# A change to a kernel

A Trainium2 kernel in raw Bass. Each change is traced through the code before it is run; then its result is given, and at the end why.

## The inputs

From the reference program:

~~~python
kernel_name = 'mk_hybrid_d1_jaxref_r8_4ddf9f'
~~~

The reference program's inputs, by name, type and shape:

~~~text
L0_attn_a_x: float32 [8, 512, 128]
L0_attn_a_Wq: float32 [128, 128]
L0_attn_a_Wk: float32 [128, 128]
L0_attn_a_Wv: float32 [128, 128]
L0_attn_a_Wo: float32 [128, 128]
L0_attn_b_Wq: float32 [6, 128, 128]
L0_attn_b_bq: float32 [6, 128]
L0_attn_b_Wk: float32 [6, 128, 128]
L0_attn_b_bk: float32 [6, 128]
L0_attn_b_Wv: float32 [6, 128, 128]
L0_attn_b_bv: float32 [6, 128]
L0_attn_b_Wo: float32 [6, 128, 128]
L0_attn_b_bo: float32 [6, 128]
L0_attn_b_ln1_w: float32 [6, 128]
L0_attn_b_ln1_b: float32 [6, 128]
L0_attn_b_W1: float32 [6, 128, 512]
L0_attn_b_b1: float32 [6, 512]
L0_attn_b_W2: float32 [6, 512, 128]
L0_attn_b_b2: float32 [6, 128]
L0_attn_b_ln2_w: float32 [6, 128]
L0_attn_b_ln2_b: float32 [6, 128]
L0_attn_b_lnf_w: float32 [128]
L0_attn_b_lnf_b: float32 [128]
L0_ffn_w_gate: float32 [352, 128]
L0_ffn_w_up: float32 [352, 128]
L0_ffn_w_down: float32 [128, 352]
~~~

## The kernel

This version passes the check below. Parts that the changes do not touch are left out, as marked.

~~~python
from contextlib import ExitStack
import concourse.bass as bass
import numpy as np
from concourse import mybir
P = 128
F32 = mybir.dt.float32
F32R = mybir.dt.float32r
BF16 = mybir.dt.bfloat16
I32 = mybir.dt.int32
ALU = mybir.AluOpType
ACT = mybir.ActivationFunctionType
AX_X = mybir.AxisListType.X
BATCH, SEQ, D = 8, 512, 128
NT = SEQ // P
LAYERS, HEADS, DFF, INNER = 6, 16, 512, 352
HD = D // HEADS
ITEMS = LAYERS * BATCH
NCH = DFF // P
EPS_LN, EPS_ATTN = 1e-5, 1e-6
# ... lines 20 to 28 left out
SLOT = 32
# ... lines 30 to 45 left out
def constants():
# ... lines 47 to 55 left out
    for h in range(HEADS):
        g, s = divmod(h, GROUPS)
        for d in range(HD):
            for part in range(3):
                row = SLOT * s + HD * part + d
# ... lines 61 to 75 left out
class Sem:
    def __init__(self, handle, per, ahead):
        self.h, self.per, self.ahead = handle, per, ahead
    def now(self, t, k=None):
        return (t + self.ahead) * self.per + (self.per if k is None else k)
    def prev(self, t):
        return (t + self.ahead) * self.per
class Steps:
    def __init__(self, eng, handle):
        self.eng, self.h, self.base, self.it, self.n, self.k = eng, handle, 0, 0, 0, 0
    def enter(self, it, n):
        self.base += self.k
        self.it, self.n, self.k = it, n, 0
    def leave(self, times):
        assert self.k == self.n, (self.k, self.n)
        self.base += self.n * times
        self.it = self.n = self.k = 0
# ... lines 93 to 97 left out
def of_batch(tile, b):
    if isinstance(b, int):
        return tile[:, b, :]
    return tile[:, bass.ds(b, 1), :].rearrange("p o n -> p (o n)")
def tiles(ap):
    return ap.rearrange("p (t n) -> p t n", t=NT)
# ... lines 104 to 107 left out
def layers_kernel(nc, x, wq, wk, wv, wo, bwqkvo, bw1, bw2, bbias, bcols, brows, wgate, wup, wdown,
                  consts, out, stages="AFBG"):
    ctx = ExitStack()
    with ctx:
        def sb(name, shape, dt=F32):
            return ctx.enter_context(nc.sbuf_tensor(name, shape, dt))
        primed = []
        def sem(name, per=1, ahead=1):
            s = Sem(ctx.enter_context(nc.semaphore(name)), per, ahead)
            if ahead:
                primed.append(s)
            return s
        def plain(name):
            return ctx.enter_context(nc.semaphore(name))
        X = sb("X", [P, BATCH, SEQ])
        C = sb("C", [P, C_EXACT])
# ... lines 124 to 136 stand in the diff
        XSC = sb("XSC", [P, NT * XBLK])
        XIN = sb("XIN", [P, NT * XBLK])
        XF = sb("XF", [P, SEQ])
        PS = ctx.enter_context(nc.psum_tensor("PS", [P, 8, 512], F32))
# ... lines 141 to 144 left out
        prep = plain("prep")
# ... lines 146 to 153 stand in the diff
        wcopied = plain("wcopied")
        def stage_end(eng, n):
            eng.drain().then_inc(stage_done, 1)
            eng.wait_ge(stage_done, 5 * n)
        f = {
# ... lines 159 to 174 left out
            "added": sem("f_added"),
# ... lines 176 to 179 left out
        ROWS = sb("ROWS", [P, 4 * LAYERS + 2, P])
# ... lines 181 to 189 left out
        AXN = sb("AXN", [P, SEQ])
# ... lines 191 to 194 left out
        a = {
            "xn": sem("a_xn"),
# ... lines 197 to 210 left out
            "added": sem("a_added"),
# ... lines 212 to 236 left out
        KZ = shared("KZ", [P, GROUPS, GROUPS, SEQ], F32R)
        NMR = shared("NMR", [P, NT, P])
        PT = shared("PT", [P, GROUPS, PCOLS])
        VT = shared("VT", [P, NT, P])
        VX = shared("VX", [P, NT, HEADS, SLOT])
        OTS = shared("OTS", [P, SEQ])
# ... lines 243 to 248 stand in the diff
        HSC = shared("HSC", [P, NT * HBLK])
# ... lines 250 to 252 left out
        H = shared("H", [P, NT, INNER])
# ... lines 254 to 260 stand in the diff
        WQS = sb("WQS", [P, P])
        EXQ = sb("EXQ", [P, SEQ])
        EXK = sb("EXK", [P, SEQ])
        KT = sb("KT", [P, NT, P])
        QF = sb("QF", [P, SEQ])
# ... lines 266 to 269 left out
        OF = sb("OF", [P, SEQ])
        RES = sb("RES", [P, SEQ])
        RES2 = sb("RES2", [P, SEQ])
        XH1 = sb("XH1", [P, SEQ])
        XH2 = sb("XH2", [P, SEQ])
        X1F = sb("X1F", [P, SEQ])
# ... lines 276 to 285 stand in the diff
            "x_turned": sem("b_x_turned", 1, 3),
# ... lines 287 to 321 left out
            "x_out": sem("b_x_out", 1, BATCH + 3),
# ... lines 323 to 325 left out
        def dve_scales(step, src, n, scale, inverse):
            step(nc.vector.tensor_reduce(scale, blocks(src), AX_X, ALU.max, apply_absolute_value=True))
            step(nc.vector.tensor_scalar(scale, scale, 1.0 / 6.0, 1e-12, ALU.mult, ALU.max))
            step(nc.vector.reciprocal(inverse, scale))
            return nc.vector.tensor_scalar(inverse, inverse, JUST_BELOW_1, None, ALU.mult)
        def dve_round(step, src, power, rounded):
            step(nc.vector.tensor_scalar(power.bitcast(I32), src.bitcast(I32), EXP_BITS, None, ALU.bitwise_and))
# ... lines 333 to 351 stand in the diff
                dve.wait_ge(f["x_scaled"].h, f["x_scaled"].now(t))
                dve_round(step, XN[:], XP[:], XT[:]).then_inc(f["x_rounded"].h, 1)
# ... lines 354 to 369 left out
            def residual(b, t):
# ... lines 371 to 397 stand in the diff
                pool.wait_ge(f[name + "_scales"].h, f[name + "_scales"].now(t, k))
                times(buf, inverse, n).then_inc(f[name + "_scaled"].h, 1)
            def quant(name, t, k, dst, src, scale, n):
                pool.wait_ge(f[name + "_rounded"].h, f[name + "_rounded"].now(t, k))
                nc.gpsimd.tensor_tensor(blocks(dst), blocks(src), over_block(scale, n), ALU.mult) \
                    .then_inc(f[name + "_quant"].h, 1)
# ... lines 404 to 423 stand in the diff
                act.wait_ge(f["x_turned"].h, f["x_turned"].now(t))
                nc.scalar.activation(XF[:], bank(0), ACT.Copy).then_inc(f["x_feat"].h, 1)
            def silu(t, i):
                act.wait_ge(f["gated"].h, f["gated"].now(t - 1, i + 1))
                act.wait_ge(f["gate_up"].h, f["gate_up"].now(t, i + 1))
                nc.scalar.activation(SG[:, i, :], bank(1 + 2 * (i % 2), INNER), ACT.Silu).then_inc(f["silu"].h, 1)
            def h_feat(t, i):
                act.wait_ge(f["down"].h, f["down"].now(t - 1, i + 1))
                act.wait_ge(f["h_turned"].h, f["h_turned"].now(t, i + 1))
                last = CHUNKS[-1][1]
                nc.scalar.activation(HF[:, i, 0:2 * P], bank(5 + i % 2, 2 * P), ACT.Copy)
                nc.scalar.activation(HF[0:last, i, 2 * P:3 * P], PS[0:last, 5 + i % 2, 2 * P:3 * P], ACT.Copy) \
                    .then_inc(f["h_feat"].h, 1)
            def slot(t, after):
                silu(t, 2)
                silu(t, 3)
                h_feat(t, 0)
                h_feat(t, 1)
                if after:
                    x_feat(t + 1)
                    silu(t + 1, 0)
                    silu(t + 1, 1)
                h_feat(t, 2)
                h_feat(t, 3)
            x_feat(first)
            silu(first, 0)
            silu(first, 1)
            with act.Fori(0, BATCH - 1) as b:
                slot(b + first, True)
            slot(first + BATCH - 1, False)
        def ffn_pe(pe, first):
            def x_turned(t):
                pe.wait_ge(f["x_feat"].h, f["x_feat"].prev(t))
# ... lines 457 to 473 left out
            def down(t, i):
                pe.wait_ge(f["h_feat"].h, f["h_feat"].now(t, i + 1))
                if i == 0:
                    pe.wait_ge(f["added"].h, f["added"].prev(t))
# ... lines 478 to 481 left out
            def slot(t, after):
                gate_up(t, 2)
                gate_up(t, 3)
                h_turned(t, 0)
                h_turned(t, 1)
                down(t, 0)
                down(t, 1)
                if after:
                    x_turned(t + 1)
                    gate_up(t + 1, 0)
                    gate_up(t + 1, 1)
                h_turned(t, 2)
                h_turned(t, 3)
                down(t, 2)
                down(t, 3)
            x_turned(first)
            gate_up(first, 0)
            gate_up(first, 1)
# ... lines 500 to 522 stand in the diff
        NMR_ROWS = NMR[:].rearrange("p t (s r) -> p t s r", r=SLOT)
        def attn_sync(sync):
            def spread(u, g):
                sync.wait_ge(a["kx"].h, a["kx"].now(u))
                sync.sem_inc(held, 1)
# ... lines 528 to 537 left out
        def attn_batches(eng, body, step=None, n=0):
# ... lines 539 to 546 left out
        def attn_pe(pe):
# ... lines 548 to 581 left out
            def mixed(u, g, n):
                pe.wait_ge(a["exps"].h, a["exps"].now(u))
                pe.wait_ge(a["v_ext"].h, a["v_ext"].now(n))
                pe.wait_ge(a["mix_copied"].h, a["mix_copied"].prev(u))
# ... lines 586 to 639 left out
            def body(n, first, last):
                for g in range(GROUPS):
# ... lines 642 to 644 left out
                    for pair in range(PAIRS):
                        for k in range(3):
# ... lines 647 to 649 left out
                            job = 3 * pair + k
# ... lines 651 to 717 left out
        def attn_act(act):
            def copy_out(made, t, dst, gives, scale=1.0):
                act.wait_ge(a[made].h, a[made].now(t))
                nc.scalar.activation(dst, bank(7), ACT.Copy, scale=scale).then_inc(a[gives].h, 1)
            def exps(u, pair, k):
                act.wait_ge(a["scores_t"].h, a["scores_t"].now(u, 3 * pair + k + 1))
                if pair == 0 and k == 0:
                    act.wait_ge(a["mixed"].h, a["mixed"].prev(u))
                two = slice(2 * pair, 2 * pair + 2)
                dst, src = {0: (PT[:, two, 0:512], PS[:, 3:5, :]),
                            1: (PT[:, two, 1024:PCOLS], PS[:, 5, :].rearrange("p (h n) -> p h n", h=2)),
                            2: (PT[:, two, 512:1024], PS[:, 3:5, :])}[k]
                nc.scalar.activation(dst, src, ACT.Exp).then_inc(a["exps"].h, 1)
            def mix_copied(u):
                act.wait_ge(a["mixed"].h, a["mixed"].now(u))
                act.wait_ge(a["mix_turned"].h, a["mix_turned"].prev(u))
# ... lines 734 to 736 left out
            def kx(u, g):
                act.wait_ge(a["kz"].h, a["kz"].prev(u))
                copy_out("k_slots", u, KX[:, g % 2, :], "kx")
            def xn_feat(n):
                act.wait_ge(a["v_proj"].h, a["v_proj"].prev(n))
                copy_out("xn_turned", n, AXF[:], "xn_feat")
            def v_tok(n):
                act.wait_ge(a["v_ext"].h, a["v_ext"].prev(n))
                copy_out("v_proj", n, VT[:].rearrange("p t f -> p (t f)"), "v_tok")
            def body(n, first, last):
                for g in range(GROUPS):
# ... lines 748 to 750 left out
                    for pair in range(PAIRS):
                        for k in range(3):
                            exps(u, pair, k)
                            job = 3 * pair + k
# ... lines 755 to 777 left out
            attn_batches(act, body)
# ... lines 779 to 792 stand in the diff
                nc.vector.scalar_tensor_tensor(QKHL[:, 2 * which + 1, :], bank(7), scale,
                                               QKHL[:, 2 * which, :].bitcast(F32), ALU.mult, ALU.subtract) \
                    .then_inc(a["qk"[which] + "_lo"].h, 1)
            def maxed(u, pair, k):
                dve.wait_ge(a["scores"].h, a["scores"].now(u, 3 * pair + k + 1))
                if pair == 0 and k == 0:
                    dve.wait_ge(a["neg_max"].h, a["neg_max"].prev(u))
# ... lines 800 to 804 left out
            def neg_max(u):
                dve.wait_ge(a["maxed"].h, a["maxed"].now(u))
                dve.wait_ge(a["max_turned"].h, a["max_turned"].prev(u))
# ... lines 808 to 811 left out
            def qxm(u, g):
                dve.wait_ge(a["max_turned"].h, a["max_turned"].now(u))
                dve.wait_ge(a["qx"].h, a["qx"].now(u))
                nc.vector.tensor_tensor(QXM[:, g, :], bank(7), QX[:, g, :].bitcast(F32), ALU.add).then_inc(a["qxm"].h, 1)
            def normed(u, g):
# ... lines 817 to 821 left out
                nc.vector.tensor_tensor(OTOK[:, :, SLOT * g:SLOT * (g + 1)].rearrange("p t (s d) -> p t s d", d=HD),
                                        turned[:, :, :, 0:HD], RSUM[:].unsqueeze(3).broadcast_to([P, NT, GROUPS, HD]),
                                        ALU.mult).then_inc(a["normed"].h, 1)
                dve.wait_ge(a["normed"].h, a["normed"].now(u))
            def added(n):
                dve.wait_ge(a["projected"].h, a["projected"].now(n))
                xs = of_batch(X[:], n)
                nc.vector.tensor_tensor(xs, xs, bank(7), ALU.add).then_inc(a["added"].h, 1)
            def body(n, first, last):
                for g in range(GROUPS):
                    u = GROUPS * n + g
                    some_after = not (last and g == GROUPS - 1)
                    for pair in range(PAIRS):
                        for k in range(3):
                            if some_after:
                                maxed(u + 1, pair, k)
# ... lines 838 to 843 stand in the diff
                                added(n - 1)
                            if g == 1 and not last:
                                if job == 3:
                                    low(n + 1, 0, HD ** -0.5)
                                if job == 4:
                                    low(n + 1, 1, 1.0)
# ... lines 850 to 855 stand in the diff
# ... lines 856 to 863 left out
        def attn_pool(pool):
            def v_ext(n):
                pool.wait_ge(a["v_tok"].h, a["v_tok"].now(n))
                pool.wait_ge(a["mixed"].h, a["mixed"].prev(GROUPS * n))
                pool.sem_inc(held, 1)
# ... lines 869 to 874 stand in the diff
# ... lines 875 to 877 left out
        def rows_of(kind, t):
            k = kind * LAYERS + t // BATCH
# ... lines 880 to 887 stand in the diff
            with eng.Fori(3, ITEMS) as t:
                if step:
                    step.enter(t - 3, n)
                slot(t, True, True, True, True)
# ... lines 892 to 896 left out
        def attnb_sync(sync):
            def head(t):
                sync.wait_ge(b["q_made"].h, b["q_made"].prev(t))
                sync.sem_inc(held, 1)
                sync.dma_start(WQS[:], bwqkvo[bass.ds(t // BATCH, 1), 0].rearrange("o i n -> i (o n)")) \
                    .then_inc(b["wq_loaded"].h, 16)
                sync.wait_ge(b["x_turned"].h, b["x_turned"].prev(t))
                sync.sem_inc(held, 1)
                sync.wait_ge(b["x_out"].h, b["x_out"].now(t - BATCH))
                sync.sem_inc(held, 1)
                sync.dma_start(BX[:], of_batch(XB[:], t % BATCH)).then_inc(b["x_loaded"].h, 16)
            def tail(u):
                sync.wait_ge(b["hidden"].h, b["hidden"].prev(u))
                sync.sem_inc(held, 1)
# ... lines 911 to 919 left out
        def attnb_pe(pe):
# ... lines 921 to 930 left out
            def slot(t, new, mix, rest, out):
                s, u = t - 1, t - 2
                if new:
                    pe.wait_ge(b["o_feat"].h, b["o_feat"].now(u))
                    pe.wait_ge(b["x_loaded"].h, b["x_loaded"].now(t))
                    turn(tiles(BX[:])).then_inc(b["x_turned"].h, 1)
# ... lines 937 to 965 left out
                if rest:
                    pe.wait_ge(b["ln1"].h, b["ln1"].now(u))
                    turn(tiles(XH1[:])).then_inc(b["x1_turned"].h, 1)
# ... lines 969 to 999 left out
        def attnb_act(act):
            def relu(u, c, k):
                act.wait_ge(b["hidden"].h, b["hidden"].now(u, c + 1))
                act.wait_ge(b["y"].h, b["y"].prev(u))
# ... lines 1004 to 1006 left out
            def slot(t, new, mix, rest, out):
                s, u = t - 1, t - 2
                if new:
                    act.wait_ge(b["x_turned"].h, b["x_turned"].now(t))
                    act.wait_ge(b["kv_made"].h, b["kv_made"].prev(t))
                    nc.scalar.activation(BXF[:], bank(0), ACT.Copy).then_inc(b["x_feat"].h, 1)
                    act.wait_ge(b["q_made"].h, b["q_made"].now(t))
                    act.wait_ge(b["q_elu"].h, b["q_elu"].prev(t))
                    nc.scalar.activation(EXQ[:], bank(1), ACT.Relu, scale=-1.0, bias=layer(BQN, t, 0)) \
                        .then_inc(b["q_min"].h, 1)
                    act.wait_ge(b["q_min"].h, b["q_min"].now(t))
                    nc.scalar.activation(EXQ[:], EXQ[:], ACT.Exp, scale=-1.0).then_inc(b["q_exp"].h, 1)
                    act.wait_ge(b["kv_made"].h, b["kv_made"].now(t))
                    act.wait_ge(b["k_elu"].h, b["k_elu"].prev(t))
                    nc.scalar.activation(EXK[:], KV4[:, :, 0:P], ACT.Relu, scale=-1.0).then_inc(b["k_min"].h, 1)
                if rest:
                    act.wait_ge(b["x1_turned"].h, b["x1_turned"].now(u))
                    act.wait_ge(b["hidden"].h, b["hidden"].prev(u))
                    nc.scalar.activation(X1F[:], bank(0), ACT.Identity, scale=layer(COLS, u, 0)[:, 0:1],
                                         bias=layer(COLS, u, 0)[:, 1:2]).then_inc(b["x1_feat"].h, 1)
                if new:
                    act.wait_ge(b["kv"].h, b["kv"].now(s))
                    nc.scalar.activation(VB[:, :, 0:P], KV4[:, :, P:2 * P], ACT.Copy).then_inc(b["v_copied"].h, 1)
                    act.wait_ge(b["k_min"].h, b["k_min"].now(t))
                    nc.scalar.activation(EXK[:], EXK[:], ACT.Exp, scale=-1.0).then_inc(b["k_exp"].h, 1)
                if rest:
                    for c, k in PIECES:
                        if c != 1:
                            relu(u, c, k)
                if mix:
                    act.wait_ge(b["o_turned"].h, b["o_turned"].now(s))
                    act.wait_ge(b["projected"].h, b["projected"].prev(s))
                    nc.scalar.activation(OF[:], bank(0), ACT.Copy).then_inc(b["o_feat"].h, 1)
# ... lines 1040 to 1056 stand in the diff
                s, u, w = t - 1, t - 2, t - 3
                if rest:
                    dve.wait_ge(b["projected"].h, b["projected"].now(u))
                    dve.wait_ge(b["ln1"].h, b["ln1"].prev(u))
                    nc.vector.tensor_tensor(RES[:], bank(4), of_batch(XB[:], u % BATCH), ALU.add) \
# ... lines 1062 to 1064 left out
                if mix:
                    dve.wait_ge(b["kv"].h, b["kv"].now(s))
                    dve.wait_ge(b["attended"].h, b["attended"].prev(s))
                    step(nc.vector.tensor_copy(KSUM[:], PS[:, 4, P:P + 1]))
                    nc.vector.tensor_tensor(KVM[:, 0:P], PS[:, 4, 0:P], C[:, C_BLOCKS:C_BLOCKS + P], ALU.mult)
                    nc.vector.tensor_scalar(KVM[:, P:P + HEADS], C[:, C_HEADOF:C_HEADOF + HEADS], KSUM[:], None,
                                            ALU.mult).then_inc(b["kv_masked"].h, 1)
                if rest:
                    dve.wait_ge(b["x1_turned"].h, b["x1_turned"].prev(u))
                    dve.wait_ge(b["x1_tok"].h, b["x1_tok"].prev(u))
                    normal("ln1", 0, u, XH1[:], RES[:])
                if out:
                    dve.wait_ge(b["y"].h, b["y"].now(w))
                    dve.wait_ge(b["x1_tok"].h, b["x1_tok"].now(w))
                    dve.wait_ge(b["ln2"].h, b["ln2"].prev(w))
# ... lines 1080 to 1083 left out
                if mix:
# ... lines 1085 to 1087 left out
                    dve.wait_ge(b["o_turned"].h, b["o_turned"].prev(s))
# ... lines 1089 to 1097 left out
                if rest:
                    dve.wait_ge(b["hidden"].h, b["hidden"].now(u, 2))
                    dve.wait_ge(b["y"].h, b["y"].prev(u))
                    nc.vector.tensor_scalar(HT[:, 1, :], bank(0), layer(COLS, u, 0)[:, 3:4], 0.0,
                                            ALU.add, ALU.max).then_inc(b["relu_dve"].h, 1)
                if new:
                    dve.wait_ge(b["k_exp"].h, b["k_exp"].now(t))
                    dve.wait_ge(b["kv"].h, b["kv"].now(s))
                    nc.vector.scalar_tensor_tensor(KT[:], K4, 1.0, EXK[:].rearrange("p (t n) -> p t n", t=NT),
                                                   ALU.add, ALU.max).then_inc(b["k_elu"].h, 1)
                if out:
                    dve.wait_ge(b["x_out"].h, b["x_out"].prev(w))
                    normal("ln2", 1, w, XH2[:], RES2[:])
# ... lines 1111 to 1120 stand in the diff
                return nc.gpsimd.tensor_tensor(tiles(dst), tiles(AFF[:]), per_token(rows_of(bias, t)), ALU.add)
            def slot(t, new, mix, rest, out):
                u, w = t - 2, t - 3
                if rest:
                    rstd("ln1", 0, u)
                    pool.wait_ge(b["ln1"].h, b["ln1"].now(u))
                    pool.wait_ge(b["y_added"].h, b["y_added"].now(u - 2))
                    pool.wait_ge(b["x_out"].h, b["x_out"].prev(u - 1))
                    affine(of_batch(X1T[:], u % 2), XH1[:], 0, 1, u, b["x1_mid"]).then_inc(b["x1_tok"].h, 1)
                if out:
                    rstd("ln2", 1, w)
                    pool.wait_ge(b["ln2"].h, b["ln2"].now(w))
# ... lines 1133 to 1161 stand in the diff
            for s in primed:
                sync.sem_inc(s.h, s.per * s.ahead)
            sync.dma_start(C[:], consts[:, 0:C_EXACT]).then_inc(loaded, 16)
            sync.dma_start(CE[:], consts[:, C_EXACT:C_ALL]).then_inc(loaded, 16)
            sync.dma_start(X[:].rearrange("p b (t f) -> p b t f", t=NT),
                           x.rearrange("b (t p) f -> p b t f", p=P)).then_inc(loaded, 16)
            for w, src in enumerate((wgate, wup)):
                for c, (c0, cn) in enumerate(CHUNKS):
                    sync.dma_start(Wraw[0:cn, (3 * w + c) * P:(3 * w + c + 1) * P], src[c0:c0 + cn, :]).then_inc(wq_loaded, 16)
            sync.dma_start(Wraw[:, 6 * P:6 * P + INNER], wdown).then_inc(wq_loaded, 16)
            sync.dma_start(BROW[:], bbias.rearrange("k l f -> (k l) f")).then_inc(loaded, 16)
            sync.dma_start(ROWS[:], brows.partition_broadcast(P)).then_inc(loaded, 16)
# ... lines 1174 to 1179 left out
            for k, w in enumerate((wq, wk, wv, wo)):
                sync.dma_start(tiles(AXN[:])[:, k, :], w).then_inc(raw_w, 16)
            sync.wait_ge(raw_w, 4 * 16)
            sync.wait_ge(bias_split, 1)
            for part in range(3):
                for k in range(5):
                    sync.dma_start(BIASW[part:part + 1, :, k * P:(k + 1) * P],
                                   BPART[k * LAYERS:(k + 1) * LAYERS, part, :]).then_inc(bias_laid, 16)
            sync.wait_ge(bias_laid, 15 * 16)
            sync.wait_ge(loaded, LOADS * 16)
# ... lines 1190 to 1197 stand in the diff
            if "F" in stages:
# ... lines 1199 to 1206 stand in the diff
            with sync.Fori(0, BATCH) as b_:
                if "G" in stages:
                    sync.wait_ge(f["added"].h, f["added"].now(b_ + (BATCH if "F" in stages else 0)))
                sync.dma_start(out[bass.ds(b_, 1)].rearrange("o (t p) f -> p (o t) f", p=P),
                               tiles(of_batch(X[:], b_))).then_inc(f["stored"], 16)
            sync.wait_ge(f["stored"], 16 * BATCH)
        @block.gpsimd
        def _(pool):
            pool.wait_ge(wscaled, 1)
            nc.gpsimd.tensor_tensor(blocks(Wraw), blocks(Wraw), over_block(flat(HF[:])[:, WBLK:2 * WBLK], WBLK), ALU.mult) \
                .then_inc(wquant, 1)
# ... lines 1218 to 1248 stand in the diff
            last = CHUNKS[-1][1]
            for w in range(2):
                nc.vector.memset(Wraw[last:P, (3 * w + 2) * P:(3 * w + 3) * P], 0.0)
            step(nc.vector.memset(neg_half[:], -0.5))
# ... lines 1253 to 1262 left out
            nc.vector.tensor_tensor(BPART[:, 2, :], brest, BPART[:, 1, :], ALU.subtract).then_inc(bias_split, 1)
# ... lines 1264 to 1268 left out
            dve.wait_ge(wq_loaded, 7 * 16)
# ... lines 1270 to 1306 stand in the diff
            pe.wait_ge(wquant, 2)
# ... lines 1308 to 1312 left out
            pe.wait_ge(raw_w, 4 * 16)
# ... lines 1314 to 1339 stand in the diff
            nc.scalar.activation(WT[:].rearrange("p k n -> p (k n)"), bank(3), ACT.Copy)
            for w in range(2):
# ... lines 1342 to 1371 stand in the diff
        "x": g["attn_a_x"], "wq": g["attn_a_Wq"], "wk": g["attn_a_Wk"], "wv": g["attn_a_Wv"], "wo": g["attn_a_Wo"],
# ... lines 1373 to 1395 left out
~~~

## The check

Each version is built for the chip and then run in the instruction-level simulator with its race detector on. The run must end, and the outputs must be finite and agree with the reference within bounds. A version can fail by a data race, a semaphore race, a deadlock, NaN or inf, wrong values, a read of memory that it has not written, or a refusal by the build. The simulator fills memory that was never written with NaN and refuses most reads of bytes that still belong to an earlier tile.

## Change 1, to the kernel above

~~~diff
--- before.py
+++ after.py
@@ -124,13 +124,12 @@
         CR = sb("CR", [P, N_EXACT], F32R)
         identb = sb("identb", [P, P], BF16)
         maskb = sb("maskb", [P, 2, P], BF16)
-        neg_half = sb("neg_half", [P, BATCH * NT])
+        neg_half = sb("neg_half", [P, NT])
         ident = C[:, C_IDENT:C_IDENT + P]
-        MV = sb("MV", [P, BATCH, NT, 2])
-        STATS = sb("STATS", [P, NT, 6])
-        MVT = sb("MVT", [P, NT, 2])
-        RSTD = sb("RSTD", [P, BATCH, NT])
-        VEPS = sb("VEPS", [P, BATCH * NT])
+        BSTATS = sb("BSTATS", [P, 4, NT, 6])
+        BMV = sb("BMV", [P, 4, NT, 2])
+        BVEPS = sb("BVEPS", [P, 4, NT])
+        RSB = sb("RSB", [P, 4, NT])
         WIN = sb("WIN", [P, 2, IPAD])
         WDN = sb("WDN", [P, 3, P])
         XN = sb("XN", [P, SEQ])
@@ -146,8 +145,14 @@
         stage_done = plain("stage_done")
         dve_step, pool_step, act_step = plain("dve_step"), plain("pool_step"), plain("act_step")
         held = plain("held")
-        stats_done = sem("stats_done", 1, 0)
-        rstd_done = sem("rstd_done", 1, 0)
+        in_stats = sem("in_stats")
+        in_rstd = sem("in_rstd")
+        mid_stats = sem("mid_stats")
+        mid_rstd = sem("mid_rstd")
+        mid_normal = sem("mid_normal")
+        mid_scaled = sem("mid_scaled")
+        mid_shifted = sem("mid_shifted")
+        x_ready = sem("x_ready")
         wscaled = plain("wscaled")
         wquant = plain("wquant")
         wturned = plain("wturned")
@@ -243,6 +248,7 @@
         OTOK = shared("OTOK", [P, NT, P])
         OFEAT = shared("OFEAT", [P, SEQ])
         shared_memory.close()
+        XB = sb("XB", [P, BATCH, SEQ])
         CE = shared("CE", [P, N_EXACT])
         XP = shared("XP", [P, SEQ])
         XT = shared("XT", [P, SEQ])
@@ -254,7 +260,6 @@
         HP = shared("HP", [P, NT, INNER])
         HR = shared("HR", [P, NT, INNER])
         shared_memory.close()
-        XB = sb("XB", [P, BATCH, SEQ])
         W1S = sb("W1S", [P, DFF])
         BX = sb("BX", [P, SEQ])
         BXF = sb("BXF", [P, SEQ])
@@ -276,10 +281,6 @@
         X1T = sb("X1T", [P, 2, SEQ])
         AFF = sb("AFF", [P, SEQ])
         HT = sb("HT", [P, NCH, SEQ])
-        BSTATS = sb("BSTATS", [P, 2, NT, 6])
-        BMV = sb("BMV", [P, 2, NT, 2])
-        BVEPS = sb("BVEPS", [P, 2, NT])
-        RSB = sb("RSB", [P, 2, NT])
         b = {
             "x_loaded": sem("b_x_loaded", 16, 3),
             "w1_loaded": sem("b_w1_loaded", 16, 3),
@@ -333,19 +334,45 @@
             step(nc.vector.tensor_scalar(power, power, 1.0, ROUND_C, ALU.max, ALU.mult))
             step(nc.vector.tensor_tensor(rounded, power, src, ALU.add))
             return nc.vector.tensor_tensor(rounded, rounded, power, ALU.subtract)
+        def per_token(row):
+            return row.unsqueeze(1).broadcast_to([P, NT, P])
         def flat(ap):
             return ap.rearrange("p t n -> p (t n)")
         WCOLS = 6 * P + INNER
         WBLK = WCOLS // QBLK
         Wraw, Wpow, Wrnd = flat(H[:])[:, 0:WCOLS], flat(HP[:])[:, 0:WCOLS], flat(HR[:])[:, 0:WCOLS]
-        def ffn_dve(dve, step, first):
+        def token_stats(dve, step, k, src, done):
+            dve.sem_inc(held, 1)
+            step(*[nc.vector.bn_stats(BSTATS[:, k, i, :], src[:, i * P:(i + 1) * P]) for i in range(NT)])
+            dve.sem_inc(held, 1)
+            step(*[nc.vector.bn_aggr(BMV[:, k, i, :], BSTATS[:, k, i, :]) for i in range(NT)])
+            nc.vector.tensor_scalar(BVEPS[:, k, :], BMV[:, k, :, 1], EPS_LN, None, ALU.add).then_inc(done.h, 1)
+        def token_rstd(pool, k, t, stats, done):
+            pool.wait_ge(stats.h, stats.now(t))
+            nc.gpsimd.tensor_tensor(RSB[:, k, :], BVEPS[:, k, :], neg_half[:], ALU.pow).then_inc(done.h, 1)
+        def token_normal(dve, k, t, rstd, dst, src):
+            dve.wait_ge(rstd.h, rstd.now(t))
+            for i in range(NT):
+                last = nc.vector.tensor_scalar(dst[:, i * P:(i + 1) * P], src[:, i * P:(i + 1) * P],
+                                               BMV[:, k, i, 0:1], RSB[:, k, i:i + 1], ALU.subtract, ALU.mult)
+            return last
+        def ffn_dve(dve, step, first, mid):
+            before_b, behind_b = mid == 0, mid == BATCH
+            inputs = first + BATCH
+            def in_norm(b):
+                if behind_b:
+                    dve.wait_ge(x_ready.h, x_ready.now(b))
+                token_stats(dve, step, 2, of_batch(X[:], b), in_stats)
+            def mid_norm(b):
+                if before_b:
+                    dve.wait_ge(f["added"].h, f["added"].now(b + first))
+                token_stats(dve, step, 3, of_batch((X if before_b else XB)[:], b), mid_stats)
+            def mid_out(b):
+                token_normal(dve, 3, b + mid, mid_rstd, of_batch(XB[:], b), of_batch((X if before_b else XB)[:], b)) \
+                    .then_inc(mid_normal.h, 1)
             def front_scales(b, t):
                 dve.wait_ge(f["x_turned"].h, f["x_turned"].prev(t))
-                ms, rs = of_batch(MV[:].rearrange("p b t s -> p b (t s)"), b), of_batch(RSTD[:], b)
-                xs = of_batch(X[:], b)
-                step(*[nc.vector.tensor_scalar(XN[:, i * P:(i + 1) * P], xs[:, i * P:(i + 1) * P],
-                                               ms[:, 2 * i:2 * i + 1], rs[:, i:i + 1],
-                                               ALU.subtract, ALU.mult) for i in range(NT)])
+                step(token_normal(dve, 2, b + inputs, in_rstd, XN[:], of_batch(X[:], b)))
                 dve.wait_ge(f["x_quant"].h, f["x_quant"].prev(t))
                 dve_scales(step, XN[:], NT * XBLK, XSC[:], XIN[:]).then_inc(f["x_scales"].h, 1)
             def front_round(t):
@@ -371,27 +398,63 @@
                 dve.wait_ge(f["down"].h, f["down"].now(t))
                 xs = of_batch(X[:], b)
                 nc.vector.tensor_tensor(xs, xs, bank(7), ALU.add).then_inc(f["added"].h, 1)
-            def slot(b, t, before, after):
+            def slot(b, t, before, after, after2):
+                if after:
+                    in_norm(b + 1)
+                if after2 and behind_b:
+                    mid_norm(b + 2)
                 hidden_scales(t, 0)
                 hidden_scales(t, 1)
                 if before:
                     residual(b - 1, t - 1)
+                    if before_b:
+                        mid_norm(b - 1)
                 if after:
                     front_scales(b + 1, t + 1)
+                if after2 and behind_b:
+                    mid_out(b + 2)
                 hidden_round(t, 0)
+                if before and before_b:
+                    mid_out(b - 1)
                 if after:
                     front_round(t + 1)
                 hidden_round(t, 1)
+            if behind_b:
+                for b in range(2):
+                    mid_norm(b)
+                    mid_out(b)
+            in_norm(0)
             front_scales(0, first)
             front_round(first)
-            slot(0, first, False, True)
-            with dve.Fori(1, BATCH - 1) as b:
+            slot(0, first, False, True, True)
+            with dve.Fori(1, BATCH - 2) as b:
                 step.enter(b - 1, FFN_DVE_STEPS)
-                slot(b, b + first, True, True)
-            step.leave(BATCH - 2)
-            slot(BATCH - 1, first + BATCH - 1, True, False)
+                slot(b, b + first, True, True, True)
+            step.leave(BATCH - 3)
+            slot(BATCH - 2, first + BATCH - 2, True, True, False)
+            slot(BATCH - 1, first + BATCH - 1, True, False, False)
             residual(BATCH - 1, first + BATCH - 1)
-        def ffn_pool(pool, first):
+            if before_b:
+                mid_norm(BATCH - 1)
+                mid_out(BATCH - 1)
+        def ffn_pool(pool, first, mid):
+            before_b, behind_b = mid == 0, mid == BATCH
+            inputs = first + BATCH
+            def in_root(b):
+                token_rstd(pool, 2, b + inputs, in_stats, in_rstd)
+            def mid_root(b):
+                token_rstd(pool, 3, b + mid, mid_stats, mid_rstd)
+            def attnb_added(b):
+                pool.wait_ge(mid_normal.h, mid_normal.now(b + mid))
+                xb, xs = of_batch(XB[:], b), of_batch(X[:], b)
+                nc.gpsimd.tensor_tensor(tiles(xb), tiles(xb), per_token(ROWS[:, 4 * LAYERS, :]), ALU.mult) \
+                    .then_inc(mid_scaled.h, 1)
+                pool.wait_ge(mid_scaled.h, mid_scaled.now(b))
+                nc.gpsimd.tensor_tensor(tiles(xb), tiles(xb), per_token(ROWS[:, 4 * LAYERS + 1, :]), ALU.add) \
+                    .then_inc(mid_shifted.h, 1)
+                pool.wait_ge(mid_shifted.h, mid_shifted.now(b))
+                pool.sem_inc(held, 1)
+                nc.gpsimd.tensor_tensor(xs, xs, xb, ALU.add).then_inc(x_ready.h, 1)
             def times(buf, scale, n):
                 return nc.gpsimd.tensor_tensor(blocks(buf), blocks(buf), over_block(scale, n), ALU.mult)
             def scaled(name, t, k, buf, inverse, n):
@@ -404,20 +467,37 @@
             n = 2 * HBLK
             def h_part(buf, pair):
                 return flat(buf[:, 2 * pair:2 * pair + 2, :])
-            def slot(t, after):
+            def slot(b, t, before, after, after2):
+                if after:
+                    in_root(b + 1)
+                if after2 and behind_b:
+                    mid_root(b + 2)
                 for pair in range(2):
                     scaled("h", t, pair + 1, h_part(H, pair), HIN[:, pair * n:(pair + 1) * n], n)
+                if before and before_b:
+                    mid_root(b - 1)
                 if after:
                     scaled("x", t + 1, 1, XN[:], XIN[:], NT * XBLK)
                 quant("h", t, 1, h_part(H, 0), h_part(HR, 0), HSC[:, 0:n], n)
                 if after:
                     quant("x", t + 1, 1, XN[:], XT[:], XSC[:], NT * XBLK)
                 quant("h", t, 2, h_part(H, 1), h_part(HR, 1), HSC[:, n:2 * n], n)
+                if after2 and behind_b:
+                    attnb_added(b + 2)
+            if behind_b:
+                for b in range(2):
+                    mid_root(b)
+                    attnb_added(b)
+            in_root(0)
             scaled("x", first, 1, XN[:], XIN[:], NT * XBLK)
             quant("x", first, 1, XN[:], XT[:], XSC[:], NT * XBLK)
-            with pool.Fori(0, BATCH - 1) as b:
-                slot(b + first, True)
-            slot(first + BATCH - 1, False)
+            slot(0, first, False, True, True)
+            with pool.Fori(1, BATCH - 2) as b:
+                slot(b, b + first, True, True, True)
+            slot(BATCH - 2, first + BATCH - 2, True, True, False)
+            slot(BATCH - 1, first + BATCH - 1, True, False, False)
+            if before_b:
+                mid_root(BATCH - 1)
         def ffn_act(act, first):
             def x_feat(t):
                 act.wait_ge(f["gate_up"].h, f["gate_up"].prev(t))
@@ -500,23 +580,6 @@
             with pe.Fori(0, BATCH - 1) as b:
                 slot(b + first, True)
             slot(first + BATCH - 1, False)
-        def stats_dve(dve, step, n, src):
-            with dve.Fori(0, BATCH) as b:
-                step.enter(b, NT + NT + 1)
-                xs = of_batch(src, b)
-                step(*[nc.vector.bn_stats(STATS[:, i, :], xs[:, i * P:(i + 1) * P]) for i in range(NT)])
-                dve.sem_inc(held, 1)
-                step(*[nc.vector.bn_aggr(MVT[:, i, :], STATS[:, i, :]) for i in range(NT)])
-                step(nc.vector.tensor_copy(of_batch(MV[:].rearrange("p b t s -> p b (t s)"), b),
-                                           MVT[:].rearrange("p t s -> p (t s)")))
-            step.leave(BATCH)
-            nc.vector.tensor_scalar(VEPS[:], MV[:].rearrange("p b t s -> p (b t) s")[:, :, 1], EPS_LN, None, ALU.add) \
-                .then_inc(stats_done.h, 1)
-            dve.wait_ge(rstd_done.h, n)
-        def stats_pool(pool, n):
-            pool.wait_ge(stats_done.h, n)
-            nc.gpsimd.tensor_tensor(RSTD[:].rearrange("p b t -> p (b t)"), VEPS[:], neg_half[:], ALU.pow) \
-                .then_inc(rstd_done.h, 1)
         SEL = CR[:, 0:4 * GROUPS * P].rearrange("p (k g n) -> p k g n", k=4, g=GROUPS)
         FIX = CR[:, C_FIX - C_EXACT:C_BASE - C_EXACT].rearrange("p (k g n) -> p k g n", k=2, g=GROUPS)
         BASE = CR[:, C_BASE - C_EXACT:C_ALL - C_EXACT]
@@ -779,14 +842,11 @@
             mix_copied(GROUPS * BATCH - 1)
             copy_out("o_turned", BATCH - 1, OFEAT[:], "o_feat")
         def attn_dve(dve, step):
+            def xn_stats(n):
+                token_stats(dve, step, 2, of_batch(X[:], n), in_stats)
             def xn(n):
-                ms, rs = of_batch(MV[:].rearrange("p b t s -> p b (t s)"), n), of_batch(RSTD[:], n)
-                xs = of_batch(X[:], n)
                 dve.wait_ge(a["xn_turned"].h, a["xn_turned"].prev(n))
-                for i in range(NT):
-                    last = nc.vector.tensor_scalar(AXN[:, i * P:(i + 1) * P], xs[:, i * P:(i + 1) * P],
-                                                   ms[:, 2 * i:2 * i + 1], rs[:, i:i + 1], ALU.subtract, ALU.mult)
-                last.then_inc(a["xn"].h, 1)
+                token_normal(dve, 2, n, in_rstd, AXN[:], of_batch(X[:], n)).then_inc(a["xn"].h, 1)
             def low(n, which, scale):
                 hi = "qk"[which] + "_hi"
                 dve.wait_ge(a[hi].h, a[hi].now(n))
@@ -838,6 +898,8 @@
                             job = 3 * pair + k
                             if job == 0 and not (first and g == 0):
                                 normed(u - 1, (g - 1) % GROUPS)
+                            if g == 0 and job == 1 and not last:
+                                xn_stats(n + 1)
                             if g == 0 and job == 3 and not last:
                                 xn(n + 1)
                             if g == 0 and job == 4 and not first:
@@ -850,6 +912,7 @@
                     if some_after:
                         neg_max(u + 1)
                         qxm(u + 1, (g + 1) % GROUPS)
+            xn_stats(0)
             xn(0)
             low(0, 0, HD ** -0.5)
             low(0, 1, 1.0)
@@ -869,6 +932,7 @@
                 nc.gpsimd.tensor_copy(VX[:, :, :, 0:HD], VT[:].rearrange("p t (h d) -> p t h d", d=HD)) \
                     .then_inc(a["v_ext"].h, 1)
             with pool.Fori(0, BATCH) as n:
+                token_rstd(pool, 2, n, in_stats, in_rstd)
                 v_ext(n)
         def layer(tile, t, n):
             k = t // BATCH
@@ -880,8 +944,6 @@
             if isinstance(k, int):
                 return ROWS[:, k, :]
             return ROWS[:, bass.ds(k, 1), :].rearrange("p o n -> p (o n)")
-        def per_token(row):
-            return row.unsqueeze(1).broadcast_to([P, NT, P])
         def attnb_slots(eng, slot, step=None, n=0):
             for t in range(3):
                 slot(t, True, t >= 1, t >= 2, False)
@@ -1040,17 +1102,9 @@
             attnb_slots(act, slot)
         def attnb_dve(dve, step):
             def stats(kind, k, src):
-                step(*[nc.vector.bn_stats(BSTATS[:, k, i, :], src[:, i * P:(i + 1) * P]) for i in range(NT)])
-                dve.sem_inc(held, 1)
-                step(*[nc.vector.bn_aggr(BMV[:, k, i, :], BSTATS[:, k, i, :]) for i in range(NT)])
-                nc.vector.tensor_scalar(BVEPS[:, k, :], BMV[:, k, :, 1], EPS_LN, None, ALU.add) \
-                    .then_inc(b[kind + "_stats"].h, 1)
+                token_stats(dve, step, k, src, b[kind + "_stats"])
             def normal(kind, k, u, dst, src):
-                dve.wait_ge(b[kind + "_rstd"].h, b[kind + "_rstd"].now(u))
-                for i in range(NT):
-                    last = nc.vector.tensor_scalar(dst[:, i * P:(i + 1) * P], src[:, i * P:(i + 1) * P],
-                                                   BMV[:, k, i, 0:1], RSB[:, k, i:i + 1], ALU.subtract, ALU.mult)
-                last.then_inc(b[kind].h, 1)
+                token_normal(dve, k, u, b[kind + "_rstd"], dst, src).then_inc(b[kind].h, 1)
             NUM4 = PS[:, 6:8, :].rearrange("p b (i n) -> p (b i) n", i=2)
             K4 = PS[:, 2:4, :].rearrange("p b (i n) -> p (b i) n", i=2)[:, :, 0:P]
             def slot(t, new, mix, rest, out):
@@ -1111,10 +1165,7 @@
             attnb_slots(dve, slot, step, ATTNB_DVE_STEPS)
         def attnb_pool(pool):
             def rstd(kind, k, u):
-                pool.wait_ge(b[kind + "_stats"].h, b[kind + "_stats"].now(u))
-                pool.wait_ge(b[kind].h, b[kind].prev(u))
-                nc.gpsimd.tensor_tensor(RSB[:, k, :], BVEPS[:, k, :], neg_half[:, 0:NT], ALU.pow) \
-                    .then_inc(b[kind + "_rstd"].h, 1)
+                token_rstd(pool, k, u, b[kind + "_stats"], b[kind + "_rstd"])
             def affine(dst, src, w, bias, t, mid):
                 nc.gpsimd.tensor_tensor(tiles(AFF[:]), tiles(src), per_token(rows_of(w, t)), ALU.mult).then_inc(mid.h, 1)
                 pool.wait_ge(mid.h, mid.now(t))
@@ -1133,29 +1184,6 @@
                     pool.wait_ge(b["x1_tok"].h, b["x1_tok"].now(u) if rest else b["x1_tok"].now(w))
                     affine(of_batch(XB[:], w % BATCH), XH2[:], 2, 3, w, b["x_mid"]).then_inc(b["x_out"].h, 1)
             attnb_slots(pool, slot)
-        def attnb_first_dve(dve, step, n):
-            stats_dve(dve, step, n, X[:])
-            normal_dve(dve, step, X[:], XB[:])
-        def attnb_last_dve(dve, step, n):
-            stats_dve(dve, step, n, XB[:])
-            normal_dve(dve, step, XB[:], XB[:])
-        def normal_dve(dve, step, src, dst):
-            with dve.Fori(0, BATCH) as b_:
-                step.enter(b_, NT)
-                ms, rs = of_batch(MV[:].rearrange("p b t s -> p b (t s)"), b_), of_batch(RSTD[:], b_)
-                xs, ys = of_batch(src, b_), of_batch(dst, b_)
-                step(*[nc.vector.tensor_scalar(ys[:, i * P:(i + 1) * P], xs[:, i * P:(i + 1) * P],
-                                               ms[:, 2 * i:2 * i + 1], rs[:, i:i + 1], ALU.subtract, ALU.mult)
-                       for i in range(NT)])
-            step.leave(BATCH)
-        def final_affine_dve(dve, step):
-            with dve.Fori(0, BATCH) as b_:
-                step.enter(b_, 3)
-                xb, xs = of_batch(XB[:], b_), of_batch(X[:], b_)
-                step(nc.vector.tensor_tensor(tiles(xb), tiles(xb), per_token(ROWS[:, 4 * LAYERS, :]), ALU.mult))
-                step(nc.vector.tensor_tensor(xb, xb, xs, ALU.add))
-                step(nc.vector.tensor_tensor(tiles(xs), tiles(xb), per_token(ROWS[:, 4 * LAYERS + 1, :]), ALU.add))
-            step.leave(BATCH)
         block = ctx.enter_context(nc.Block())
         @block.sync
         def _(sync):
@@ -1190,8 +1218,6 @@
             n = 1
             stage_end(sync, n)
             if "A" in stages:
-                n += 1
-                stage_end(sync, n)
                 attn_sync(sync)
                 n += 1
                 stage_end(sync, n)
@@ -1199,8 +1225,6 @@
                 n += 1
                 stage_end(sync, n)
             if "B" in stages:
-                n += 1
-                stage_end(sync, n)
                 attnb_sync(sync)
                 n += 1
                 stage_end(sync, n)
@@ -1218,31 +1242,22 @@
             pool.wait_ge(wscaled, 2)
             nc.gpsimd.tensor_tensor(blocks(Wraw), blocks(Wrnd), over_block(flat(HF[:])[:, 0:WBLK], WBLK), ALU.mult) \
                 .then_inc(wquant, 1)
-            n, m, first = 1, 0, 0
+            n = 1
             stage_end(pool, n)
             if "A" in stages:
-                stats_pool(pool, m + 1)
-                m, n = m + 1, n + 1
-                stage_end(pool, n)
                 attn_pool(pool)
                 n += 1
                 stage_end(pool, n)
             if "F" in stages:
-                stats_pool(pool, m + 1)
-                ffn_pool(pool, first)
-                m, n, first = m + 1, n + 1, BATCH
+                ffn_pool(pool, 0, 0)
+                n += 1
                 stage_end(pool, n)
             if "B" in stages:
-                stats_pool(pool, m + 1)
-                n += 1
-                stage_end(pool, n)
                 attnb_pool(pool)
-                stats_pool(pool, m + 2)
-                m, n = m + 2, n + 1
+                n += 1
                 stage_end(pool, n)
             if "G" in stages:
-                stats_pool(pool, m + 1)
-                ffn_pool(pool, first)
+                ffn_pool(pool, BATCH, BATCH)
         @block.vector
         def _(dve):
             step = Steps(dve, dve_step)
@@ -1270,37 +1285,26 @@
             dve_scales(step, Wraw, WBLK, flat(HF[:])[:, 0:WBLK], flat(HF[:])[:, WBLK:2 * WBLK]).then_inc(wscaled, 1)
             dve.wait_ge(wquant, 1)
             dve_round(step, Wraw, Wpow, Wrnd).then_inc(wscaled, 1)
-            n, m, first = 1, 0, 0
+            n = 1
             stage_end(dve, n)
             if "A" in stages:
                 nc.vector.memset(KZ[:].bitcast(I32), 0)
                 nc.vector.memset(NMR[:], 0.0)
                 step(nc.vector.memset(VX[:], 0.0))
                 nc.vector.memset(VX[:, :, :, HD:HD + 1], 1.0)
-                stats_dve(dve, step, m + 1, X[:])
-                m, n = m + 1, n + 1
-                stage_end(dve, n)
                 attn_dve(dve, step)
                 n += 1
                 stage_end(dve, n)
             if "F" in stages:
-                stats_dve(dve, step, m + 1, X[:])
-                ffn_dve(dve, step, first)
-                m, n, first = m + 1, n + 1, BATCH
+                ffn_dve(dve, step, 0, 0)
+                n += 1
                 stage_end(dve, n)
             if "B" in stages:
-                attnb_first_dve(dve, step, m + 1)
-                n += 1
-                stage_end(dve, n)
                 attnb_dve(dve, step)
-                dve.wait_ge(b["x_out"].h, b["x_out"].now(ITEMS - 1))
-                attnb_last_dve(dve, step, m + 2)
-                final_affine_dve(dve, step)
-                m, n = m + 2, n + 1
+                n += 1
                 stage_end(dve, n)
             if "G" in stages:
-                stats_dve(dve, step, m + 1, X[:])
-                ffn_dve(dve, step, first)
+                ffn_dve(dve, step, BATCH, BATCH)
         @block.tensor
         def _(pe):
             pe.wait_ge(loaded, LOADS * 16)
@@ -1314,26 +1318,22 @@
             for k in range(4):
                 last = nc.tensor.transpose(PS[:, 3, k * P:(k + 1) * P], AXN[:, k * P:(k + 1) * P], ident)
             last.then_inc(wturned, 1)
-            n, first = 1, 0
+            n = 1
             stage_end(pe, n)
             if "A" in stages:
-                n += 1
-                stage_end(pe, n)
                 attn_pe(pe)
                 n += 1
                 stage_end(pe, n)
             if "F" in stages:
-                ffn_pe(pe, first)
-                n, first = n + 1, BATCH
+                ffn_pe(pe, 0)
+                n += 1
                 stage_end(pe, n)
             if "B" in stages:
-                n += 1
-                stage_end(pe, n)
                 attnb_pe(pe)
                 n += 1
                 stage_end(pe, n)
             if "G" in stages:
-                ffn_pe(pe, first)
+                ffn_pe(pe, BATCH)
         @block.scalar
         def _(act):
             act.wait_ge(wturned, 1)
@@ -1342,30 +1342,26 @@
                 nc.scalar.activation(WIN[:, w, :], bank(w, IPAD), ACT.Copy)
             for c, (c0, cn) in enumerate(CHUNKS):
                 nc.scalar.activation(WDN[0:cn, c, :], PS[0:cn, 2, c * P:(c + 1) * P], ACT.Copy)
-            n, first = 1, 0
+            n = 1
             stage_end(act, n)
             if "A" in stages:
-                n += 1
-                stage_end(act, n)
                 attn_act(act)
                 n += 1
                 stage_end(act, n)
             if "F" in stages:
-                ffn_act(act, first)
-                n, first = n + 1, BATCH
+                ffn_act(act, 0)
+                n += 1
                 stage_end(act, n)
             if "B" in stages:
-                n += 1
-                stage_end(act, n)
                 attnb_act(act)
                 n += 1
                 stage_end(act, n)
             if "G" in stages:
-                ffn_act(act, first)
-FFN_DVE_STEPS = 22
+                ffn_act(act, BATCH)
+FFN_DVE_STEPS = 35
 ATTNB_DVE_STEPS = 19
 LOADS = 13
-ATTN_DVE_STEPS = 8
+ATTN_DVE_STEPS = 16
 def arrays(**given):
     g = {name.removeprefix("L0_"): np.asarray(a) for name, a in given.items()}
     laid = {
~~~

### Trace

1. Hunks in order.
   - `neg_half` shrinks to [P, NT]. `MV/STATS/MVT/RSTD/VEPS` give way to `BSTATS/BMV/BVEPS/RSB` with 4 slots.
   - Semaphores: two removed, eight added, each primed by 1.
   - `XB` moves in front of `CE`. The late `BSTATS` group goes.
   - `token_stats`, `token_rstd`, `token_normal` are added and `per_token` is hoisted.
   - FFN DVE and Pool gain `mid` work and peeled slots (DVE loop 1..5). `stats_dve/stats_pool` are removed.
   - Attention: `xn_stats`, plus `token_rstd` in the Pool loop.
   - Attnb: the helpers are shared and the `b[kind].prev` wait is dropped. The first/last/affine passes are removed.
   - Stage barriers are removed on five engines. Step constants become 35 and 16.

2. Addresses. `XB` is 8*512*4 = 16384 bytes. It used to lie on the bytes of `CE` and `XP`; that would clobber it now that F writes it. After the move it sits at the base and the FFN scratch starts 16 KiB higher, while `W1S` and later keep their offsets. Could a prologue-initialised buffer in the `W1S..HT` span now be hit by the shifted `H/HP/HR`? The attention group over the same base has `KZ` 32768, `PT` at least 16 KiB and `VX` 8192, all written in stage A, so little in that span could survive A in the passing code. Where prologue scratch `BPART` and `BROW` lie is left out. Growth: persistent buffers shrink, and the FFN group plus 16 KiB looks smaller than the attention group's roughly 100 KiB. No space fault.

3. Barriers. Printed calls per engine: n=1, A gives 2, F gives 3, B gives 4, on sync, Pool, DVE, PE and ACT alike. `stage_end` waits for `5 * n`, so the five counts agree.

4. The removed barrier after the A memsets. `KZ`, `NMR` and `VX` are memset by DVE and the next barrier is gone. Can Pool's `VX` write in `v_ext(0)` or sync's `KZ` spread overtake them? `v_ext(0)` waits `v_tok`, which descends from `v_proj`, `xn_feat`, `xn_turned` and `a["xn"]`. That increment sits on DVE's last normalise, issued after the memsets. The Trainium skill calls the VectorE queue strict FIFO but demands a semaphore for a data dependency. `step(nc.vector.memset(VX[:], 0.0))` and the eight steps of `xn_stats(0)` are waits after the memsets, so all of them are done before `xn`. `spread` waits `kx`, further down the same chain. Closed.

5. Step counts. FFN trip: `in_norm` 8, one mid statistics pass 8, `front_scales` 1+3, `front_round` 3, hidden scales 6, hidden rounds 6. The sum is 35. In the loop `before`, `after` and `after2` are all true, so either value of `mid` gives exactly one `mid_norm`. The loop runs b=1..5, five trips, and `step.leave(BATCH - 3)` is 5. Attention adds 8 to 8, giving 16. Attnb keeps 4+4 per statistics call, so 19 stands.

6. Semaphore values. `now(t)` is t+2 with prime 1. `in_stats`: attention t=0..7 waits 2..9. FFN F has `inputs`=8, waits 10..17. G has `inputs`=16, waits 18..25. Each producer call increments once. `mid_stats/mid_rstd/mid_normal`: F uses 0..7, G uses 8..15. `mid_scaled`, `mid_shifted` and `x_ready` are used only in G with t=b: the first increment makes 2, as `now(0)` asks. Priming by sync precedes its first barrier.

7. Stage F by hand.
   - Slot 0: `in_norm(1)`, hidden scales, `front_scales(1)`; Pool's `in_root(1)` comes first in its slot.
   - Slot 3: `in_norm(4)`, `residual(2)`, `mid_norm(2)` with `f["added"].now(2)`, `front_scales(4)`, `hidden_round(t,0)`, `mid_out(2)`. Pool: `in_root(4)`, two `scaled("h")`, `mid_root(2)`, `scaled("x")`. The h scales come from DVE before the residual; `mid_root(2)` needs the residual, which needs `down` of the previous item, whose Pool work is finished. No cycle.
   - Slot 7 does mid 6, and the tail does mid 7 on both engines.
   - X[4] statistics precede residual(4), which comes in slot 5.

8. Stage G by hand.
   - Start: DVE mid 0, mid 1, `in_norm(0)`; Pool root 0, add 0, root 1, add 1, `in_root(0)`. `mid_out(1)` needs root 1, which needs add 0, which needs `mid_out(0)`. Closed.
   - Slot 0: mid 2 starts and Pool adds 2 at its slot end. DVE's slot 1 `in_norm(2)` waits `x_ready` 4, met after that add; Pool's preceding `quant("h", t, 2, ...)` needs `hidden_round(t,1)`, already in DVE's slot 0.
   - Slot 5 handles mid 7, slot 6 takes `in_norm(7)`, slot 7 takes none.
   - Values: XB*gamma + beta, then added to X, equals the old final affine up to rounding.

9. Small buffers. Can `BVEPS[:,2]` for b+1 be written while Pool reads b? `token_normal` for b waited `in_rstd`, so no. Can Pool overwrite `RSB` while DVE still reads it? Pool waits for the next statistics increment, and `token_stats` has eight waited steps between the old normalise and that increment. That also covers the dropped attnb wait: in attnb, stats(u+1) follows normal(u) on DVE. `BMV` slot k is rewritten only by `bn_aggr`, after the waited `bn_stats`, so normalise reads are over. Slots 2 and 3 keep input and mid apart.

10. `step(token_normal(...))` signals only the last of four instructions. `dve_scales` then reads all of `XN`. The queue is FIFO and the wait is on the last one, so its completion implies the three before it. Closed.

11. Pool's three chained adds: each waits on the previous one's own semaphore. All operands are SBUF, legal for Pool. `ROWS` is loaded in the prologue.

12. Attention Pool order: `token_rstd(n)` then `v_ext(n)`. DVE's `xn(n+1)` at g=0 job 3 now needs `v_ext(n)` issued and past. That needs `mixed` of 4n-1, already needed by `normed(u-1)` at job 0, and `v_tok(n)`. Where PE places `v_proj(n)` and ACT places `v_tok(n)` is left out. For n=0 these lie in front of or early in the first batch; a cycle would need `v_proj(n)` to lie behind work that waits on `xn(n+1)` or later scores. Printed lines show none. X[n+1] is read at job 1, before its `added`.

13. Stage B: sync reads `XB` after barrier 3, and DVE's `XB` writes drain before it. Barrier 4 has Pool drain the last `x_out` before G. `neg_half[:]` matches [P, NT] everywhere.

14. Weighing. No printed line yields a fault. The riskiest new access is F's and G's use of `XB` beside live FFN scratch, closed by `XB = sb("XB", ...)` placed before `CE`. Next is Pool's write of X in G, closed by `dve.wait_ge(x_ready.h, x_ready.now(b))`. The residual doubt is the unseen place of `v_proj` against the new Pool order. The forecast is a pass.

Verdict before the run: it passes the check (chance of passing: 83 in 100).

### Result

The version passed the check.

## Why change 1 passed

A near version read memory that it had not written, or went out of bounds:

~~~text
RuntimeError: Attempt to read data for sbuf tensor XB (id: 61) accessed memory that's potentially conflicting with
  - XP (line 236, 
~~~

From that version to this one:

~~~diff
--- before.py
+++ after.py
@@ -249,4 +249,5 @@
         OFEAT = shared("OFEAT", [P, SEQ])
         shared_memory.close()
+        XB = sb("XB", [P, BATCH, SEQ])
         CE = shared("CE", [P, N_EXACT])
         XP = shared("XP", [P, SEQ])
@@ -260,5 +261,4 @@
         HR = shared("HR", [P, NT, INNER])
         shared_memory.close()
-        XB = sb("XB", [P, BATCH, SEQ])
         W1S = sb("W1S", [P, DFF])
         BX = sb("BX", [P, SEQ])
@@ -343,4 +343,5 @@
         Wraw, Wpow, Wrnd = flat(H[:])[:, 0:WCOLS], flat(HP[:])[:, 0:WCOLS], flat(HR[:])[:, 0:WCOLS]
         def token_stats(dve, step, k, src, done):
+            dve.sem_inc(held, 1)
             step(*[nc.vector.bn_stats(BSTATS[:, k, i, :], src[:, i * P:(i + 1) * P]) for i in range(NT)])
             dve.sem_inc(held, 1)
@@ -453,4 +454,5 @@
                     .then_inc(mid_shifted.h, 1)
                 pool.wait_ge(mid_shifted.h, mid_shifted.now(b))
+                pool.sem_inc(held, 1)
                 nc.gpsimd.tensor_tensor(xs, xs, xb, ALU.add).then_inc(x_ready.h, 1)
             def times(buf, scale, n):
~~~

The riskiest change is that `XB` is now live during the FFN stages. In F, `mid_out` writes it item by item while later items still run. In G, `mid_norm`, `mid_out` and `attnb_added` use it beside `XP`, `XT` and `H`.

`XB = sb("XB", [P, BATCH, SEQ])` now stands after the attention group closes and before `CE`. The FFN group is therefore laid out above its 16384 bytes per partition. `W1S` still follows `XB` after the second close.

In the near version `XB` was allocated after that second close, so it reused the group's bytes. Its run stopped at a read of `XB` conflicting with `XP`, which `dve_round` writes. The message is cut off and does not name the instruction, so the exact read is not known.

Before the change the same placement was safe, because `attnb_first_dve` filled `XB` after stage F and `final_affine_dve` finished with it before G. The deciding rule is that tensors sharing bytes must not be live together. It comes from the allocation order in the code and from the message. The two `held` increments also differ, but the message does not concern them, and their effect alone is not run.

On a chip. No chip run of this version is shown, and a pass in the simulator leaves that open.

The trace in hindsight. The forecast was right. Steps 5 to 8 recount correctly: 35 and 16 steps, five loop trips, `in_stats` waits 2..9, 10..17 and 18..25. Step 11 is false in "three chained adds": `attnb_added` has one `ALU.mult` and two `ALU.add`; its waits are as stated. Steps 2, 4, 9 and 12 lean on left-out lines (space total, the chain down to `v_proj`, the attnb statistics calls, PE's order). The pass settles the doubts about space and Pool order for the build and simulator only.

To carry over. When a change fuses a pass into a stage that used to run apart from it, check that every buffer the pass touches is allocated outside the scratch group that this stage reuses.
